# Transformer layers, gated linear attention and routed experts on one NeuronCore

A Trainium2 kernel in raw Bass, and a series of changes to it. Each change is traced through the code, then its result is given.

The kernel keeps the residual activations of all sequences in `x_sb` and runs three parts in turn: four transformer layers, a gated linear-attention block and a layer of eight experts. In the transformer each step attends over one group of G = 4 sequences while it runs the feed-forward of the step before, with a first step, a `Fori` body and a last step. PE writes matmul results into PSUM banks, ScalarE and VectorE empty them, Pool does the gathers and bias additions, and SP issues the plain loads. Within a part, every order across engines is an explicit semaphore: `mm_ready` and `mm_taken` count the uses of each bank, `link` chains dependent VectorE instructions, and counters such as `consts_in` and `ln1_done` mark loads and finished tiles.

## The inputs

The reference program's inputs, by name, type and shape:

~~~text
x: int32 [32, 128]
L0_tok_tok_emb: float32 [50257, 256]
L0_tok_pos_emb: float32 [256, 256]
L0_tok_wq: float32 [4, 256, 256]
L0_tok_wk: float32 [4, 256, 256]
L0_tok_wv: float32 [4, 256, 256]
L0_tok_w_proj: float32 [4, 256, 256]
L0_tok_b_proj: float32 [4, 256]
L0_tok_ln1_w: float32 [4, 256]
L0_tok_ln1_b: float32 [4, 256]
L0_tok_ln2_w: float32 [4, 256]
L0_tok_ln2_b: float32 [4, 256]
L0_tok_w1: float32 [4, 256, 1024]
L0_tok_b1: float32 [4, 1024]
L0_tok_w2: float32 [4, 1024, 256]
L0_tok_b2: float32 [4, 256]
L0_attn_W_in: float32 [256, 256]
L0_attn_b_in: float32 [256]
L0_attn_W_qkva: float32 [2048, 256]
L0_attn_b_qkva: float32 [2048]
L0_attn_W_y: float32 [256, 512]
L0_attn_b_y: float32 [256]
L0_attn_W_out: float32 [256, 256]
L0_attn_b_out: float32 [256]
L0_attn_h0_re: float32 [8, 32, 32]
L0_attn_h0_im: float32 [8, 32, 32]
L0_ffn_Wr: float32 [256, 8]
L0_ffn_W1: float32 [8, 256, 1024]
L0_ffn_W2: float32 [8, 1024, 256]
~~~

## The kernel

This version passes the check below. Parts that the changes do not touch are left out, as marked.

~~~python
from contextlib import ExitStack
import concourse.bass as bass
from concourse import mybir
F32 = mybir.dt.float32
BF16 = mybir.dt.bfloat16
I32 = mybir.dt.int32
U32 = mybir.dt.uint32
ALU = mybir.AluOpType
ACT = mybir.ActivationFunctionType
AX = mybir.AxisListType
P = 128
B, T, D = 32, 128, 256
KC = D // P
LAYERS, HEADS = 4, 16
HD = D // HEADS
HV = HD + 1
FF = 4 * D
FC = FF // P
G = 4
STEPS_L = B // G
STEPS = LAYERS * STEPS_L
GT = G * T
UNITS = 4 * G
EPS = 1e-5
MASKED = -1e30
RSQRT_MAGIC = 0x5F3759DF
# ... lines 27 to 31 left out
    def __init__(self, kind, i):
        self.kind, self.i = kind, i
# ... lines 34 to 47 left out
NBANK = 3
GATHERS = 4
def bank_of(step, name, idx):
# ... lines 51 to 59 left out
    return bank, firsts + (step.i - 1) * per + before
def norm_group(dve, link, x_sb, g, dst, done, small):
    stats, means, rstd, scratch, varc = small
    for t in range(G):
        last = dve.bn_stats(stats[:, t, :], x_sb[:, g * G + t, :])
    link(last)
    rs, sc, va, mean = rstd[:, :, 0], scratch[:, :, 0], varc[:, :, 0], means[:, :, 0]
    dve.tensor_tensor(mean, stats[:, :, 1], stats[:, :, 4], ALU.add)
    dve.tensor_tensor(sc, stats[:, :, 1], stats[:, :, 4], ALU.subtract)
    link(dve.tensor_tensor(va, stats[:, :, 2], stats[:, :, 5], ALU.add))
    dve.tensor_scalar(mean, mean, 0.5, None, ALU.mult)
    link(dve.scalar_tensor_tensor(sc, sc, 0.25, sc, ALU.mult, ALU.mult))
    link(dve.scalar_tensor_tensor(va, va, 1.0 / D, sc, ALU.mult, ALU.add))
    link(dve.tensor_scalar(va, va, EPS, None, ALU.add))
    link(dve.tensor_scalar(sc.bitcast(I32), va.bitcast(I32), 1, None, ALU.logical_shift_right))
    link(dve.tensor_scalar(rs.bitcast(I32), sc.bitcast(I32), -1.0, float(RSQRT_MAGIC), ALU.mult, ALU.add))
    for _ in range(3):
        link(dve.scalar_tensor_tensor(sc, rs, -0.5, rs, ALU.mult, ALU.mult))
        link(dve.tensor_tensor(sc, sc, va, ALU.mult))
        link(dve.scalar_tensor_tensor(rs, sc, 1.5, rs, ALU.add, ALU.mult))
    for t in range(G):
        last = dve.tensor_scalar(dst[:, t, :], x_sb[:, g * G + t, :], means[:, t, :], rstd[:, t, :],
                                 ALU.subtract, ALU.mult)
    last.then_inc(done, 1)
def transformer(nc, ctx, x_sb, ins, consts):
    def sb(name, shape, dt=F32):
        return ctx.enter_context(nc.sbuf_tensor(name, shape, dt))
    def sem(name):
        return ctx.enter_context(nc.semaphore(name))
# ... lines 89 to 92 left out
    w2 = sb("w2", [P, FC, D])
    ln1 = sb("ln1", [P, 2 * KC])
    ln2 = sb("ln2", [P, 2 * KC])
    b1 = sb("b1", [P, FC])
    bproj = sb("bproj", [P, D])
    b2 = sb("b2", [P, D])
    idx = sb("idx", [P, B], I32)
    pos = sb("pos", [P, D])
    xhat1 = sb("xhat1", [P, G, D])
    xhat2 = sb("xhat2", [P, G, D])
    stats = sb("stats", [P, G, 6])
    means = sb("means", [P, G, 1])
    rstd = sb("rstd", [P, G, 1])
# ... lines 106 to 120 left out
    def bank(name):
        return ctx.enter_context(nc.psum_tensor(name, [P, 512], F32))
# ... lines 123 to 129 left out
    embedded = sem("embedded")
    attn_w_in = sem("attn_w_in")
    ffn_w_in = sem("ffn_w_in")
    mm_ready = [sem(f"mm_ready{n}") for n in range(NBANK)]
    mm_taken = [sem(f"mm_taken{n}") for n in range(NBANK)]
    ones_set = sem("ones_set")
    ln1_done = sem("ln1_done")
    ln2_done = sem("ln2_done")
    bproj_added = sem("bproj_added")
    b2_added = sem("b2_added")
    scores_ready = sem("scores_ready")
    scores_taken = sem("scores_taken")
    probs_ready = sem("probs_ready")
    probsT_ready = sem("probsT_ready")
    probsT_taken = sem("probsT_taken")
    pv_done = sem("pv_done")
    ctx_taken = sem("ctx_taken")
    dve_chain = sem("dve_chain")
    N_ATTN_W, N_FFN_W, N_CONST = 6, 5, 5
    x_tok = ins["tok_emb"]
    block = ctx.enter_context(nc.Block())
    def layer_of(i):
        return i // STEPS_L
    def group(i):
        return i % STEPS_L
    @block.sync
    def _(sp):
        sp.dma_start(idx[:, :], ins["idxT"]).then_inc(idx_in, 16)
        sp.dma_start(pos[:, :], ins["pos_emb"][0:T, :]).then_inc(idx_in, 16)
        sp.dma_start(ident[:, :], ins["ident"]).then_inc(consts_in, 16)
        sp.dma_start(ident16[:, :], ins["ident16"]).then_inc(consts_in, 16)
        sp.dma_start(causal[:, 0, :], ins["causal"]).then_inc(consts_in, 16)
        sp.dma_start(causal[:, 1, :], ins["causal"]).then_inc(consts_in, 16)
        sp.dma_start(half_masks[:, :], ins["half_masks"]).then_inc(consts_in, 16)
        def row_bcast(name, l):
            return ins[name][bass.ds(l, 1), :].to_broadcast([P, D])
        def load_attn(l):
            for n, w in enumerate(("wq", "wk", "wv")):
                sp.dma_start(wqkv[:, :, n * D:(n + 1) * D],
# ... lines 169 to 193 left out
    def _(pool):
        pool.memset(v1[:, :, :, HD:HV].rearrange("p g h o -> p (g h) o"), 1.0).then_inc(ones_set, 1)
        pool.wait_ge(idx_in, 32)
        def gather(b, n):
            pool.indirect_dma_start(out=x_sb[:, b, :], out_offset=None, in_=x_tok[:, :],
                                    in_offset=bass.IndirectOffsetOnAxis(ap=idx[:, b:b + 1], axis=0)
                                    ).then_inc(rows_in[n], 16)
        def add_pos(b, n):
            pool.wait_ge(rows_in[n], 16 * (b // GATHERS + 1))
            pool.tensor_tensor(x_sb[:, b, :], x_sb[:, b, :], pos[:, :], ALU.add).then_inc(embedded, 1)
        for b in range(GATHERS):
            gather(b, b)
        for b in range(B):
            add_pos(b, b % GATHERS)
            if b + GATHERS < B:
                gather(b + GATHERS, b % GATHERS)
        def bproj_add(i):
            xg = x_sb[:, bass.ds(group(i) * G, G), :]
            pool.wait_ge(attn_w_in, 16 * N_ATTN_W * (layer_of(i) + 1))
            pool.wait_ge(ln1_done, i + 1)
            pool.tensor_tensor(xg, xg, bproj[:, :].unsqueeze(1).to_broadcast([P, G, D]), ALU.add).then_inc(bproj_added, 1)
        def b2_add(i):
            xg = x_sb[:, bass.ds(group(i) * G, G), :]
            pool.wait_ge(ffn_w_in, 16 * N_FFN_W * (layer_of(i) + 1))
            pool.wait_ge(ln2_done, i + 1)
            pool.tensor_tensor(xg, xg, b2[:, :].unsqueeze(1).to_broadcast([P, G, D]), ALU.add).then_inc(b2_added, 1)
        bproj_add(0)
        with pool.Fori(1, STEPS) as i:
            b2_add(i - 1)
            bproj_add(i)
        b2_add(STEPS - 1)
    @block.tensor
    def _(pe):
        def open_bank(step, name, idx):
            n, before = bank_of(step, name, idx)
            at_least(pe, mm_taken[n], before)
            return ps_mm[n], mm_ready[n]
# ... lines 231 to 238 left out
        def taken(step, name, idx):
            n, before = bank_of(step, name, idx)
            pe.wait_ge(mm_taken[n], before + 1)
        def qkv(step):
            i = step.i
            pe.wait_ge(attn_w_in, 16 * N_ATTN_W * (layer_of(i) + 1))
            taken(step, "T1", 1)
            for w, name in enumerate(("Q", "K")):
# ... lines 247 to 259 left out
        def scores(step, u):
            i, t, q = step.i, u // 4, u % 4
            ps = ps_scores[u % 2]
            pe.matmul(ps[:, :], ident16[:, :], causal[:, :, :], start=True, stop=False)
            rows = slice(32 * q, 32 * q + 32)
            for m in range(KC):
                mm = pe.matmul(ps[:, m * 2 * T:(m + 1) * 2 * T], qT[rows, m, t * T:(t + 1) * T],
                               kT[rows, m, :, t * T:(t + 1) * T], start=False, stop=(m == KC - 1))
            mm.then_inc(scores_ready, 1)
# ... lines 269 to 284 left out
        def turn_ctx(step, t):
            ps, ready = open_bank(step, "CT", t)
            pe.wait_ge(ctx_taken, G * step.i + t + 1)
            for c in range(KC):
                mm = pe.transpose(ps[:, c * T:(c + 1) * T], ctx_sb[:, t % 2, c * P:(c + 1) * P], ident[:, :])
            mm.then_inc(ready, 1)
        def project(step, t):
            ps, ready = open_bank(step, "PJ", t)
            taken(step, "CT", t)
            for c in range(KC):
                mm = pe.matmul(ps[:, 0:D], ctxT[:, t % 2, c, :], wproj[:, c, :], start=(c == 0), stop=(c == KC - 1))
            mm.then_inc(ready, 1)
        def ffn_piece(step, u):
            i = step.i
            if u < FC:
                ps, ready = open_bank(step, "F1", u)
                if u == 0:
                    pe.wait_ge(ffn_w_in, 16 * N_FFN_W * (layer_of(i - 1) + 1))
                    taken(step, "T2", 1)
                for c in range(KC):
                    mm = pe.matmul(ps[:, :], w1[:, c, u * P:(u + 1) * P], x2T[:, c, :], start=(c == 0), stop=(c == KC - 1))
                mm.then_inc(ready, 1)
                return
            t, half = (u - FC) // 2, u % 2
            if half == 0:
                open_bank(step, "F2", t)
                if t == 0:
                    taken(step, "F1", FC - 1)
            n, _ = bank_of(step, "F2", t)
            for f in range(4 * half, 4 * half + 4):
                mm = pe.matmul(ps_mm[n][:, 0:D], hidT[:, f, t * T:(t + 1) * T], w2[:, f, :],
                               start=(f == 0), stop=(f == FC - 1))
            if half == 1:
                mm.then_inc(mm_ready[n], 1)
        def run(step):
            i, attn, ffn = step.i, step.kind != "last", step.kind != "first"
            if attn:
                turn(step, "T1", xhat1, (ln1_done, i + 1))
                qkv(step)
            if ffn:
                turn(step, "T2", xhat2, (ln2_done, i))
            if attn:
                taken(step, "Q", 1)
                taken(step, "K", 1)
                scores(step, 0)
                scores(step, 1)
                taken(step, "V", 1)
            for u in range(UNITS):
                if ffn:
                    ffn_piece(step, u)
                if attn:
                    turn_probs(step, u)
                    if u + 2 < UNITS:
                        scores(step, u + 2)
                    if u >= 1:
                        values(step, u - 1)
                    if u >= 6 and u % 4 == 2:
                        turn_ctx(step, (u - 6) // 4)
                    if u >= 7 and u % 4 == 3:
                        project(step, (u - 7) // 4)
            if attn:
                values(step, UNITS - 1)
                turn_ctx(step, G - 1)
                project(step, G - 1)
        pe.wait_ge(consts_in, 16 * N_CONST)
        run(Step("first", 0))
        with pe.Fori(1, STEPS) as i:
            run(Step("body", i))
        run(Step("last", STEPS))
    @block.scalar
    def _(act):
        def take(step, name, idx):
            n, before = bank_of(step, name, idx)
            act.wait_ge(mm_ready[n], before + 1)
            return ps_mm[n], mm_taken[n]
        def scale_turned(step, name, ln, dst):
            for c in range(KC):
                ps, taken = take(step, name, c)
                act.activation(dst[:, c, :], ps[:, :], ACT.Identity, bias=ln[:, KC + c:KC + c + 1],
                               scale=ln[:, c:c + 1]).then_inc(taken, 1)
        def keys(step):
            for m in range(KC):
                ps, taken = take(step, "K", m)
                act.activation(kT[:, m, 0, :], ps[:, :], ACT.Copy, scale=half_masks[:, 0:1])
                act.activation(kT[:, m, 1, :], ps[:, :], ACT.Copy, scale=half_masks[:, 1:2]).then_inc(taken, 1)
        def exps(step, u):
            i = step.i
            act.wait_ge(scores_taken, UNITS * i + u + 1)
            act.activation(probs[:, u % 2, :], shifted[:, u % 2, :], ACT.Exp, scale=float(D) ** -0.5).then_inc(probs_ready, 1)
        def take_probsT(step, u):
            i = step.i
# ... lines 376 to 380 left out
        def hidden(step, c):
            ps, taken = take(step, "F1", c)
            act.activation(hidT[:, c, :], ps[:, :], ACT.Relu, bias=b1[:, c:c + 1]).then_inc(taken, 1)
        def run(step):
            i, attn, ffn = step.i, step.kind != "last", step.kind != "first"
            if attn:
                act.wait_ge(attn_w_in, 16 * N_ATTN_W * (layer_of(i) + 1))
                scale_turned(step, "T1", ln1, x1T)
                keys(step)
            if ffn:
                act.wait_ge(ffn_w_in, 16 * N_FFN_W * (layer_of(i - 1) + 1))
                scale_turned(step, "T2", ln2, x2T)
            if attn:
                exps(step, 0)
            for u in range(UNITS):
                if ffn and u < FC:
                    hidden(step, u)
                if attn:
                    if u + 1 < UNITS:
                        exps(step, u + 1)
                    take_probsT(step, u)
                    if u >= 6 and u % 4 == 2:
                        take_ctx(step, (u - 6) // 4)
            if attn:
                take_ctx(step, G - 1)
        act.wait_ge(consts_in, 16 * N_CONST)
        run(Step("first", 0))
        with act.Fori(1, STEPS) as i:
            run(Step("body", i))
        run(Step("last", STEPS))
    LINKS_STEP = 2 * 16 + UNITS + G
    @block.vector
    def _(dve):
        links, before_step = [0], [0]
        def link(ins):
            links[0] += 1
            ins.then_inc(dve_chain, 1)
            dve.wait_ge(dve_chain, before_step[0] + links[0])
        def take(step, name, idx):
            n, before = bank_of(step, name, idx)
            dve.wait_ge(mm_ready[n], before + 1)
            return ps_mm[n], mm_taken[n]
        def norm(i, dst, done):
            norm_group(dve, link, x_sb, group(i), dst, done, (stats, means, rstd, scratch, varc))
        def norm1(i, rows):
            dve.wait_ge(embedded, rows)
            norm(i, xhat1, ln1_done)
        def norm2(step):
            n, per = (len(step_uses("body")) - 1) % NBANK, len(step_uses("body")) // NBANK
            firsts = sum(1 for at, use in enumerate(step_uses("first")) if use and at % NBANK == n)
            dve.wait_ge(mm_taken[n], firsts + (step.i - 1) * per)
            norm(step.i - 1, xhat2, ln2_done)
        def softmax_shift(step, u):
# ... lines 434 to 438 left out
            dve.tensor_tensor(shifted[:, u % 2, :].rearrange("p (h s) -> p h s", h=4), ps,
                              mx.unsqueeze(2).to_broadcast([P, 4, T]), ALU.subtract).then_inc(scores_taken, 1)
        def take_context(step, t):
            i = step.i
            dve.wait_ge(pv_done, UNITS * i + 4 * t + 4)
            ps = ps_ctx[:, 0:HEADS * HV].rearrange("p (h v) -> p h v", v=HV)
            link(dve.reciprocal(rsum[:, :], ps[:, :, HD]))
            dve.tensor_tensor(ctx_sb[:, t % 2, :].rearrange("p (h v) -> p h v", v=HD), ps[:, :, 0:HD],
                              rsum[:, :].unsqueeze(2).to_broadcast([P, HEADS, HD]), ALU.mult).then_inc(ctx_taken, 1)
        def add_projection(step, t):
            xt = x_sb[:, group(step.i) * G + t, :]
            ps, taken = take(step, "PJ", t)
            if t == 0:
                dve.wait_ge(bproj_added, step.i + 1)
            dve.tensor_tensor(xt, ps[:, 0:D], xt, ALU.add).then_inc(taken, 1)
        def add_ffn(step, t):
            xt = x_sb[:, group(step.i - 1) * G + t, :]
            ps, taken = take(step, "F2", t)
            if t == 0:
                dve.wait_ge(b2_added, step.i)
            dve.tensor_tensor(xt, ps[:, 0:D], xt, ALU.add).then_inc(taken, 1)
        def run(step):
            i, attn, ffn = step.i, step.kind != "last", step.kind != "first"
            if attn:
                for m in range(KC):
                    ps, taken = take(step, "Q", m)
                    dve.tensor_copy(qT[:, m, :], ps[:, :]).then_inc(taken, 1)
            if ffn:
                norm2(step)
            if attn:
                for n in range(2):
                    ps, taken = take(step, "V", n)
                    dve.tensor_copy(v1[:, 2 * n:2 * n + 2, :, 0:HD].rearrange("p t h v -> p (t h) v"),
                                    ps[:, :].rearrange("p (h v) -> p h v", v=HD)).then_inc(taken, 1)
                softmax_shift(step, 0)
            for u in range(UNITS):
                if attn:
                    if u + 1 < UNITS:
                        softmax_shift(step, u + 1)
                    if u >= 5 and u % 4 == 1:
                        take_context(step, (u - 5) // 4)
                    if u >= 8 and u % 4 == 0:
                        add_projection(step, (u - 8) // 4)
                    if u == 9:
                        norm1(i + 1, 2 * G if step.kind == "first" else B)
                if ffn and u >= FC and u % 2 == 1:
                    add_ffn(step, (u - FC) // 2)
            if attn:
                add_projection(step, G - 2)
                take_context(step, G - 1)
                add_projection(step, G - 1)
        norm1(0, G)
        run(Step("first", 0))
        head, links[0] = links[0], 0
        with dve.Fori(1, STEPS) as i:
            before_step[0] = head + (i - 1) * LINKS_STEP
            run(Step("body", i))
        assert links[0] == LINKS_STEP
        before_step[0], links[0] = head + (STEPS - 1) * LINKS_STEP, 0
        run(Step("last", STEPS))
class Banks:
    def __init__(self, nc, ctx, tag, uses, n=8):
        self.ps = [ctx.enter_context(nc.psum_tensor(f"ps_{tag}{k}", [P, 512], F32)) for k in range(n)]
        self.ready = [ctx.enter_context(nc.semaphore(f"{tag}_ready{k}")) for k in range(n)]
        self.taken = [ctx.enter_context(nc.semaphore(f"{tag}_taken{k}")) for k in range(n)]
# ... lines 504 to 506 left out
    def count(self, use, r):
        k = self.at[use]
        return k % self.n, r * self.per[k % self.n] + k // self.n
LA_HEADS, LA_D = 8, 32
LEVELS = [1, 2, 4, 8, 16, 32, 64]
MASK_LEVELS = 5
COMPS = ["are", "aim", "kre", "kim", "qre", "qim"]
TILES = LA_HEADS // 2
LA_ROUNDS = B // G
def linear_attention(nc, ctx, x_sb, ins, consts):
    def sb(name, shape, dt=F32):
        return ctx.enter_context(nc.sbuf_tensor(name, shape, dt))
    def sem(name):
        return ctx.enter_context(nc.semaphore(name))
# ... lines 521 to 523 left out
    w_comp = sb("w_comp", [P, KC, len(COMPS) * D])
    w_v = sb("w_v", [P, KC, 2 * D])
    w_y = sb("w_y", [P, 2 * KC, D])
    w_out = sb("w_out", [P, KC, D])
    h0 = sb("h0", [P, TILES, 2 * LA_D])
    bias_cols = sb("bias_cols", [P, 2 * len(COMPS) + 2 * KC])
    v_bias = sb("v_bias", [P, 2 * D])
    out_bias = sb("out_bias", [P, D])
    level_masks = sb("level_masks", [P, MASK_LEVELS, T // 2], U32)
    stats = sb("la_stats", [P, G, 6])
    means = sb("la_means", [P, G, 1])
    rstd = sb("la_rstd", [P, G, 1])
    scratch = sb("la_scratch", [P, G, 1])
# ... lines 537 to 543 left out
    yT = arena2[:, :].rearrange("p (c t) -> p c t", c=2 * KC)
    arena3 = sb("arena3", [P, 2 * N2])
    xhat = arena3[:, 0:N2].rearrange("p (g d) -> p g d", g=G)
    xT = arena3[:, N2:2 * N2].rearrange("p (c t) -> p c t", c=KC)
    y_sb = arena3[:, :].rearrange("p (g d) -> p g d", g=G)
    uT = sb("uT", [P, KC, GT])
    decay = sb("decay", [P, N2])
    neg_qim = sb("neg_qim", [P, N2])
    q12 = sb("q12", [P, 2, TILES, GT])
    k12 = sb("k12", [P, TILES, GT])
    totals = sb("totals", [P, 2 * TILES * GT])
    v_sb = sb("v_sb", [P, G, LA_HEADS, 3 * LA_D])
    def total(m):
# ... lines 557 to 561 left out
    uses += [("D", h, pair) for h in range(LA_HEADS) for pair in range(2)]
    uses += [("S", m, h) for m in LEVELS for h in range(LA_HEADS)]
    uses += [("Y", g) for g in range(G)] + [("YT", g) for g in range(G)]
    uses += [("Z", m) for m in range(KC)] + [("O", g) for g in range(G)]
    banks = Banks(nc, ctx, "la", uses)
    weights_in = sem("la_weights_in")
    ln_done = sem("la_ln_done")
    bias_added = sem("la_bias_added")
    mag_ready = sem("mag_ready")
    root_ready = sem("root_ready")
    decay_ready = sem("decay_ready")
    q_ready = sem("q_ready")
    k_ready = sem("k_ready")
    negq_ready = sem("negq_ready")
    decay_stacked = sem("decay_stacked")
# ... lines 577 to 585 left out
    N_W = 10
    N_TOTALS = len(LEVELS) - 1
# ... lines 588 to 591 left out
    def _(sp):
# ... lines 593 to 597 left out
        sp.dma_start(h0[:, :, :], ins["la_h0"]).then_inc(weights_in, 16)
        sp.dma_start(bias_cols[:, :], ins["la_bias_cols"]).then_inc(weights_in, 16)
        sp.dma_start(v_bias[:, :], ins["la_v_bias"].to_broadcast([P, 2 * D])).then_inc(weights_in, 16)
        sp.dma_start(out_bias[:, :], ins["la_out_bias"].to_broadcast([P, D])).then_inc(weights_in, 16)
        sp.dma_start(level_masks[:, :, :], ins["la_masks"]).then_inc(weights_in, 16)
        def stack(dst, src, imaginary, done):
            src = src.rearrange("p (c t) -> p c t", c=KC)
            for j in range(4):
                rows = 64 * (j % 2) + 32 * imaginary
                sp.dma_start(dst[rows:rows + 32, j // 2:TILES:2, :], src[32 * j:32 * j + 32, :, :]).then_inc(done, 16)
        with sp.Fori(0, LA_ROUNDS) as r:
            sp.wait_ge(decay_ready, r + 1)
# ... lines 610 to 621 left out
    def _(pe):
        pe.wait_ge(weights_in, 16 * N_W)
        with pe.Fori(0, LA_ROUNDS) as r:
            def open_bank(use):
                n, before = banks.count(use, r)
                pe.wait_ge(banks.taken[n], before + 1)
                return banks.ps[n], banks.ready[n]
            def taken(use):
                n, before = banks.count(use, r)
                pe.wait_ge(banks.taken[n], before + 2)
# ... lines 632 to 643 left out
                    mm = pe.matmul(ps[:, :], w_in[:, c, m * P:(m + 1) * P], xT[:, c, :], start=(c == 0), stop=(c == KC - 1))
                mm.then_inc(ready, 1)
            for n, comp in enumerate(COMPS):
                for m in range(KC):
                    ps, ready = open_bank((comp, m))
                    if n == 0 and m == 0:
                        taken(("U", KC - 1))
                    for c in range(KC):
                        mm = pe.matmul(ps[:, :], w_comp[:, c, n * D + m * P:n * D + (m + 1) * P], uT[:, c, :],
                                       start=(c == 0), stop=(c == KC - 1))
                    mm.then_inc(ready, 1)
            for g in range(G):
                ps, ready = open_bank(("V", g))
# ... lines 657 to 670 left out
            for n, m in enumerate(LEVELS):
                for h in range(LA_HEADS):
                    rows, c = slice(64 * (h % 2), 64 * (h % 2) + 64), h // 2
                    ps, ready = open_bank(("S", m, h))
                    if h % 2 == 0:
                        pe.wait_ge(q_scaled, (TILES * (len(LEVELS) + 1)) * r + TILES * n + c + 1)
                        if n > 0:
                            pe.wait_ge(k_scaled, (TILES * (len(LEVELS) - 1)) * r + TILES * (n - 1) + c + 1)
                    for g in range(G):
                        tok = slice(g * T, (g + 1) * T)
                        right = q12[rows, :, c, tok].rearrange("p i (n s m) -> p i n s m", s=2, m=m)[:, :, :, 1, :]
                        mm = pe.matmul(ps[:, g * T:(g + 1) * T], k12[rows, c, tok], right, start=True, stop=True)
                    mm.then_inc(ready, 1)
            pe.wait_ge(q_scaled, (TILES * (len(LEVELS) + 1)) * (r + 1))
            taken(("S", LEVELS[MASK_LEVELS - 1], LA_HEADS - 1))
            for g in range(G):
# ... lines 687 to 712 left out
                for c in range(2 * KC):
                    mm = pe.matmul(ps[:, :], w_y[:, c, m * P:(m + 1) * P], yT[:, c, :], start=(c == 0), stop=(c == 2 * KC - 1))
                mm.then_inc(ready, 1)
            for g in range(G):
                ps, ready = open_bank(("O", g))
                if g == 0:
                    taken(("Z", KC - 1))
                for c in range(KC):
                    mm = pe.matmul(ps[:, 0:D], uT[:, c, g * T:(g + 1) * T], w_out[:, c, :], start=(c == 0), stop=(c == KC - 1))
                mm.then_inc(ready, 1)
    @block.scalar
    def _(act):
        act.wait_ge(weights_in, 16 * N_W)
        with act.Fori(0, LA_ROUNDS) as r:
            def take(use):
                n, before = banks.count(use, r)
                act.wait_ge(banks.ready[n], before + 1)
                return banks.ps[n], banks.taken[n]
            def gated(name, first):
                for m in range(KC):
                    ps, taken = take((name, m))
                    col = 2 * len(COMPS) + first + m
                    act.activation(uT[:, m, :], ps[:, :], ACT.Silu, bias=bias_cols[:, col:col + 1]).then_inc(taken, 1)
            for c in range(KC):
                ps, taken = take(("T", c))
                act.activation(xT[:, c, :], ps[:, :], ACT.Copy).then_inc(taken, 1)
            gated("U", 0)
            for n, comp in enumerate(COMPS):
                for m in range(KC):
                    ps, taken = take((comp, m))
                    act.activation(raw[comp][:, m * GT:(m + 1) * GT], ps[:, :], ACT.Identity,
                                   bias=bias_cols[:, KC * n + m:KC * n + m + 1]).then_inc(taken, 1)
            act.wait_ge(mag_ready, r + 1)
            act.activation(tmp[3], tmp[2], ACT.Sqrt).then_inc(root_ready, 1)
            act.wait_ge(q_ready, r + 1)
            act.activation(neg_qim[:, :], raw["qim"], ACT.Copy, scale=-1.0).then_inc(negq_ready, 1)
            for m in LEVELS[MASK_LEVELS:]:
                for h in range(LA_HEADS):
                    ps, taken = take(("S", m, h))
                    src = ps[:, :].rearrange("p (g i t) -> p g i t", g=G, i=2)
                    for b in range(T // (2 * m)):
                        rows = slice(2 * m * b, 2 * m * b + m)
                        last = act.activation(s_all[rows, h, :, :, 2 * m * b + m:2 * m * (b + 1)],
                                              src[rows, :, :, m * b:m * (b + 1)], ACT.Copy)
                    last.then_inc(taken, 1)
            for g in range(G):
                ps, taken = take(("Y", g))
                act.activation(y_sb[:, g, :], ps[:, :], ACT.Copy).then_inc(taken, 1)
            for g in range(G):
                ps, taken = take(("YT", g))
                act.activation(yT[:, :, g * T:(g + 1) * T], ps[:, :].rearrange("p (c t) -> p c t", c=2 * KC),
                               ACT.Copy).then_inc(taken, 1)
            gated("Z", KC)
    @block.gpsimd
    def _(pool):
        pool.wait_ge(weights_in, 16 * N_W)
        with pool.Fori(0, LA_ROUNDS) as r:
            xg = x_sb[:, bass.ds(r * G, G), :]
            pool.wait_ge(ln_done, r + 1)
            pool.tensor_tensor(xg, xg, out_bias[:, :].unsqueeze(1).to_broadcast([P, G, D]), ALU.add).then_inc(bias_added, 1)
            pool.wait_ge(decay_stacked, 16 * 8 * (r + 1))
            for n, m in enumerate(LEVELS[:-1]):
                pairs = total(m).rearrange("p (n s) -> p n s", s=2)
                if n > 0:
                    pool.wait_ge(totals_ready, N_TOTALS * r + n)
                pool.tensor_tensor(total(2 * m), pairs[:, :, 0], pairs[:, :, 1], ALU.mult).then_inc(totals_ready, 1)
            pool.wait_ge(totals_ready, N_TOTALS * (r + 1))
            for n, m in enumerate(LEVELS[:-1]):
                for c in range(TILES):
                    k, before = banks.count(("S", m, 2 * c + 1), r)
                    pool.wait_ge(banks.ready[k], before + 1)
                    left = blocks(k12[:, c, :], m)[:, :, 0, :]
                    nb = GT // (2 * m)
                    right_total = total(m).rearrange("p (c n s) -> p c n s", c=TILES, s=2)[:, c, :, 1]
                    pool.tensor_tensor(left, left, right_total.unsqueeze(2).to_broadcast([P, nb, m]),
                                       ALU.mult).then_inc(k_scaled, 1)
    @block.vector
    def _(dve):
        dve.wait_ge(weights_in, 16 * N_W)
        for n in range(8):
            dve.sem_inc(banks.taken[n], 1)
        links = [0]
        LINKS = 16 + 8 + 2 * len(LEVELS) + 2
        with dve.Fori(0, LA_ROUNDS) as r:
            def link(ins):
                links[0] += 1
                ins.then_inc(chain, 1)
                dve.wait_ge(chain, r * LINKS + links[0])
            def take(use):
                n, before = banks.count(use, r)
                dve.wait_ge(banks.ready[n], before + 1)
                return banks.ps[n], banks.taken[n]
            norm_group(dve, link, x_sb, r, xhat, ln_done, (stats, means, rstd, scratch, varc))
            n, before = banks.count(("aim", 1), r)
            dve.wait_ge(banks.taken[n], before + 2)
            mag2 = tmp[2]
            dve.tensor_tensor(tmp[0], raw["are"], raw["are"], ALU.mult)
            link(dve.tensor_tensor(tmp[1], raw["aim"], raw["aim"], ALU.mult))
            dve.tensor_tensor(mag2, tmp[0], tmp[1], ALU.add).then_inc(mag_ready, 1)
            dve.wait_ge(mag_ready, r + 1)
            link(dve.tensor_scalar(tmp[0], mag2, 1.0, None, ALU.add))
# ... lines 814 to 823 left out
            for m in LEVELS:
# ... lines 825 to 836 left out
                link(dve.tensor_tensor(right(raw["aim"]), part(2), part(3), ALU.add))
            def turn_by_phase(re, im, sign, done):
                dve.tensor_tensor(tmp[0], raw[re], raw["are"], ALU.mult)
                dve.tensor_tensor(tmp[1], raw[im], raw["aim"], ALU.mult)
                dve.tensor_tensor(tmp[2], raw[im], raw["are"], ALU.mult)
                link(dve.tensor_tensor(tmp[3], raw[re], raw["aim"], ALU.mult))
                dve.tensor_tensor(raw[re], tmp[0], tmp[1], ALU.subtract if sign > 0 else ALU.add)
                dve.tensor_tensor(raw[im], tmp[2], tmp[3], ALU.add if sign > 0 else ALU.subtract).then_inc(done, 1)
                dve.wait_ge(done, r + 1)
            n, before = banks.count(("kim", 1), r)
            dve.wait_ge(banks.taken[n], before + 2)
# ... lines 848 to 851 left out
            for g in range(G):
# ... lines 853 to 856 left out
                dve.scalar_tensor_tensor(v_sb[:, g, :, 0:LA_D], src[:, :, LA_D:2 * LA_D], -1.0,
                                         bias[:, :, LA_D:2 * LA_D], ALU.mult, ALU.subtract).then_inc(v_ready, 1)
                dve.wait_ge(v_ready, G * r + g + 1)
                dve.sem_inc(taken, 1)
            def scale_queries(n, c):
                if n == 0:
# ... lines 863 to 866 left out
                    one = total(1).rearrange("p (c t) -> p c t", c=TILES)[:, c, :]
                    dve.tensor_tensor(q, q, one.unsqueeze(1).to_broadcast([P, 2, GT]), ALU.mult).then_inc(q_scaled, 1)
                    return
                m = LEVELS[n - 1]
# ... lines 871 to 874 left out
                for i in range(2):
                    q = blocks(q12[:, i, c, :], m)[:, :, 1, :]
                    left_total = total(m).rearrange("p (c n s) -> p c n s", c=TILES, s=2)[:, c, :, 0]
                    last = dve.tensor_tensor(q, q, left_total.unsqueeze(2).to_broadcast([P, nb, m]), ALU.mult)
                last.then_inc(q_scaled, 1)
            for c in range(TILES):
                for h in (2 * c, 2 * c + 1):
                    for pair in range(2):
                        ps, taken = take(("D", h, pair))
                        dst = s_all[:, h, 2 * pair:2 * pair + 2, :, :].rearrange("p g i t -> p (g i) t")
                        dve.tensor_tensor(dst, ps[:, :].rearrange("p (n t) -> p n t", n=4),
                                          ident[:, :].unsqueeze(1).to_broadcast([P, 4, T]), ALU.mult).then_inc(taken, 1)
                scale_queries(0, c)
            for n, m in enumerate(LEVELS):
# ... lines 889 to 893 left out
                        ps, taken = take(("S", m, h))
                        dve.sem_inc(passed, 1)
                        dst = s_all[:, h].rearrange("p g i (n s m) -> p (g i) n s m", s=2, m=m)[:, :, :, 1, :]
                        mask = level_masks[:, n, :].rearrange("p (n m) -> p n m", m=m)
                        dve.copy_predicated(dst, mask.unsqueeze(1).to_broadcast([P, 2 * G, T // (2 * m), m]),
                                            ps[:, :].rearrange("p (a n m) -> p a n m", a=2 * G, m=m)).then_inc(taken, 1)
            dve.wait_ge(bias_added, r + 1)
            for g in range(G):
                xt = x_sb[:, r * G + g, :]
                ps, taken = take(("O", g))
                dve.tensor_tensor(xt, ps[:, 0:D], xt, ALU.add).then_inc(taken, 1)
        assert links[0] == LINKS, links[0]
EXPERTS, CAP = 8, B * T // 8
SLOTS = EXPERTS * CAP
CG = CAP // P
def experts(nc, ctx, x_sb, ins, consts, out):
    def sb(name, shape, dt=F32):
        return ctx.enter_context(nc.sbuf_tensor(name, shape, dt))
    def sem(name):
        return ctx.enter_context(nc.semaphore(name))
    ident = consts[0]
    slots_in = nc.dram_tensor("slots_in", [2 * SLOTS, D], F32, kind="Internal").ap()
    slots_out = nc.dram_tensor("slots_out", [SLOTS, D], F32, kind="Internal").ap()
# ... lines 917 to 971 left out
    ps_T = [ctx.enter_context(nc.psum_tensor(f"ps_rT{n}", [P, 512], F32)) for n in range(KC)]
    ps_r = ctx.enter_context(nc.psum_tensor("ps_r", [P, 512], F32))
    N_W = 5
    ROUNDS = B // G
# ... lines 976 to 1017 left out
    def _(pool):
        pool.memset(zeros[:, :], 0.0).then_inc(zeros_set, 1)
        pool.wait_ge(zeroed, 16 * 8)
        pool.wait_ge(slots_ready, 1)
        for b in range(B):
            pool.indirect_dma_start(out=slots_in[:, :], out_offset=bass.IndirectOffsetOnAxis(ap=slot_to[:, b:b + 1], axis=0),
                                    in_=xn[:, b, :], in_offset=None).then_inc(scattered, 16)
        for par in range(2):
            pool.wait_ge(y_stored[par], 16 * (EXPERTS // 2 + 1))
        pool.wait_ge(scattered, 16 * B)
        for b in range(B):
            if b >= GATHERS:
                pool.wait_ge(combined, b - GATHERS + 1)
            pool.indirect_dma_start(out=xn[:, b, :], out_offset=None, in_=slots_out[:, :],
                                    in_offset=bass.IndirectOffsetOnAxis(ap=slot_from[:, b:b + 1], axis=0)
                                    ).then_inc(gathered[b % GATHERS], 16)
# ... lines 1034 to 1054 left out
            def open_bank(use):
                n, before_ = banks.count(use, r)
                pe.wait_ge(banks.taken[n], before_ + 1)
                return banks.ps[n], banks.ready[n]
            def taken(use):
                n, before_ = banks.count(use, r)
                pe.wait_ge(banks.taken[n], before_ + 2)
# ... lines 1062 to 1086 left out
    def _(act):
        with act.Fori(0, ROUNDS) as r:
            act.wait_ge(rT_ready, r + 1)
            for c in range(KC):
                last = act.activation(xnT[:, c, :], ps_T[c][:, :], ACT.Copy)
            last.then_inc(rT_taken, 1)
        act.wait_ge(shifted_ready, 1)
        act.activation(expd[:, :, :], expd[:, :, :], ACT.Exp).then_inc(exp_ready, 1)
        with act.Fori(0, EXPERTS // 2) as r:
            def take(use):
                n, before_ = banks.count(use, r)
                act.wait_ge(banks.ready[n], before_ + 1)
                return banks.ps[n], banks.taken[n]
            for par in range(2):
                for c in range(KC):
                    ps, taken = take(("T", par, c))
                    act.activation(rowsT[:, par, c, :], ps[:, :], ACT.Copy).then_inc(taken, 1)
                for f in range(FC):
                    ps, taken = take(("F1", par, f))
                    act.activation(hidT[:, par, f, :], ps[:, :], ACT.Relu).then_inc(taken, 1)
    @block.vector
    def _(dve):
# ... lines 1109 to 1116 left out
        def link(ins):
            links[0] += 1
            ins.then_inc(chain, 1)
            dve.wait_ge(chain, base[0] + links[0])
# ... lines 1121 to 1134 left out
        link(dve.tensor_reduce(top[:, :], logits[:, :, :], AX.X, ALU.max))
        dve.tensor_tensor(expd[:, :, :], logits[:, :, :], wide(top[:, :]), ALU.subtract).then_inc(shifted_ready, 1)
        link(dve.tensor_tensor(hit[:, :, :], logits[:, :, :], wide(top[:, :]), ALU.is_equal))
        link(dve.tensor_tensor(hit[:, :, :], hit[:, :, :], order, ALU.mult))
        link(dve.tensor_reduce(first[:, :], hit[:, :, :], AX.X, ALU.max))
        dve.tensor_tensor(chosen[:, :, :], order, wide(first[:, :]), ALU.is_equal).then_inc(chosen_ready, 1)
        dve.wait_ge(exp_ready, 1)
        link(dve.tensor_reduce(weight[:, :], expd[:, :, :], AX.X, ALU.add))
        link(dve.reciprocal(weight[:, :], weight[:, :]))
# ... lines 1144 to 1172 left out
        for b in range(B):
            dve.wait_ge(gathered[b % GATHERS], 16 * (b // GATHERS + 1))
            dve.scalar_tensor_tensor(x_sb[:, b, :], xn[:, b, :], weight[:, b:b + 1], x_sb[:, b, :], ALU.mult,
                                     ALU.add).then_inc(combined, 1)
def program(nc, ins, outs):
    with ExitStack() as ctx:
        def sb(name, shape, dt=F32):
            return ctx.enter_context(nc.sbuf_tensor(name, shape, dt))
        x_sb = sb("x_sb", [P, B, D])
        ident = sb("ident", [P, P])
        ident16 = sb("ident16", [P, P], BF16)
        causal = sb("causal", [P, 2, 2 * T], BF16)
        half_masks = sb("half_masks", [P, 2])
        with ExitStack() as part:
            transformer(nc, part, x_sb, ins, (ident, ident16, causal, half_masks))
        with ExitStack() as part:
            linear_attention(nc, part, x_sb, ins, (ident,))
        with ExitStack() as part:
            experts(nc, part, x_sb, ins, (ident,), outs[0])
_OUTS = [((B, T, D), "float32")]
def lay_out(inputs):
    import ml_dtypes
    import numpy as np
    def tok(name):
        return np.ascontiguousarray(inputs["L0_tok_" + name])
    def cols(a):
        return a.reshape(a.shape[0], -1, P).transpose(0, 2, 1)
    a = {"idxT": np.asarray(inputs["x"]).T, "tok_emb": tok("tok_emb"), "pos_emb": tok("pos_emb")}
    for name in ("wq", "wk", "wv", "w_proj", "w1", "w2", "b_proj", "b2"):
        a[name] = tok(name)
    a["b1_cols"] = cols(tok("b1"))
    a["ln1_cols"] = np.concatenate([cols(tok("ln1_w")), cols(tok("ln1_b"))], axis=2)
    a["ln2_cols"] = np.concatenate([cols(tok("ln2_w")), cols(tok("ln2_b"))], axis=2)
    row = np.arange(P)
    a["ident"] = np.eye(P, dtype=np.float32)
    a["ident16"] = np.eye(P).astype(ml_dtypes.bfloat16)
    mask = np.where(row[None, :] > row[:, None], MASKED, 0.0)
    a["causal"] = np.concatenate([mask, mask], axis=1).astype(ml_dtypes.bfloat16)
    even = (row % (2 * HD) < HD)
    a["half_masks"] = np.stack([even, ~even], axis=1).astype(np.float32)
    def la(name):
        return np.asarray(inputs["L0_attn_" + name])
    a["la_w_in"] = la("W_in").T
    parts = la("W_qkva").reshape(D, 4, 2, D)
# ... lines 1217 to 1246 left out
def kernel(**inputs):
# ... lines 1248 to 1253 left out
    for name, a in lay_out(inputs).items():
        arrays[f"in_{name}_dram"] = a
        ins[name] = nc.dram_tensor(f"in_{name}_dram", a.shape, _mybir.dt.from_np(a.dtype), kind="ExternalInput").ap()
    outs = [nc.dram_tensor(f"out_{i}_dram", shape, _mybir.dt.from_np(_np.dtype(dtype)), kind="ExternalOutput").ap()
# ... lines 1258 to 1262 left out
~~~

## The check

Each version is built for the chip and then run in the instruction-level simulator with its race detector on. The run must end, and the outputs must be finite and agree with the reference within bounds. A version can fail by a data race (a PSUM bank conflict among them), a semaphore race, a deadlock, NaN or inf, wrong values, a read of memory that it has not written, or a refusal by the build. The simulator fills memory that was never written with NaN and refuses most reads of bytes that still belong to an earlier tile.

## Change 1, to the kernel above

~~~diff
--- before.py
+++ after.py
@@ -96,6 +96,7 @@
     b1 = sb("b1", [P, FC])
     bproj = sb("bproj", [P, D])
     b2 = sb("b2", [P, D])
+    causal32 = sb("causal32", [P, T])
     idx = sb("idx", [P, B], I32)
     pos = sb("pos", [P, D])
     xhat1 = sb("xhat1", [P, G, D])
@@ -133,6 +134,7 @@
     mm_ready = [sem(f"mm_ready{n}") for n in range(NBANK)]
     mm_taken = [sem(f"mm_taken{n}") for n in range(NBANK)]
     ones_set = sem("ones_set")
+    masks_cast = sem("masks_cast")
     ln1_done = sem("ln1_done")
     ln2_done = sem("ln2_done")
     bproj_added = sem("bproj_added")
@@ -145,7 +147,7 @@
     pv_done = sem("pv_done")
     ctx_taken = sem("ctx_taken")
     dve_chain = sem("dve_chain")
-    N_ATTN_W, N_FFN_W, N_CONST = 6, 5, 5
+    N_ATTN_W, N_FFN_W, N_CONST = 6, 5, 3
     x_tok = ins["tok_emb"]
     block = ctx.enter_context(nc.Block())
     def layer_of(i):
@@ -157,9 +159,7 @@
         sp.dma_start(idx[:, :], ins["idxT"]).then_inc(idx_in, 16)
         sp.dma_start(pos[:, :], ins["pos_emb"][0:T, :]).then_inc(idx_in, 16)
         sp.dma_start(ident[:, :], ins["ident"]).then_inc(consts_in, 16)
-        sp.dma_start(ident16[:, :], ins["ident16"]).then_inc(consts_in, 16)
-        sp.dma_start(causal[:, 0, :], ins["causal"]).then_inc(consts_in, 16)
-        sp.dma_start(causal[:, 1, :], ins["causal"]).then_inc(consts_in, 16)
+        sp.dma_start(causal32[:, :], ins["causal"]).then_inc(consts_in, 16)
         sp.dma_start(half_masks[:, :], ins["half_masks"]).then_inc(consts_in, 16)
         def row_bcast(name, l):
             return ins[name][bass.ds(l, 1), :].to_broadcast([P, D])
@@ -347,6 +347,8 @@
                 turn_ctx(step, G - 1)
                 project(step, G - 1)
         pe.wait_ge(consts_in, 16 * N_CONST)
+        pe.wait_ge(masks_cast, 1)
+        pe.wait_ge(ones_set, 1)
         run(Step("first", 0))
         with pe.Fori(1, STEPS) as i:
             run(Step("body", i))
@@ -487,6 +489,9 @@
                 add_projection(step, G - 2)
                 take_context(step, G - 1)
                 add_projection(step, G - 1)
+        dve.wait_ge(consts_in, 16 * N_CONST)
+        dve.tensor_copy(ident16[:, :], ident[:, :])
+        dve.tensor_copy(causal[:, :, :], causal32[:, :].unsqueeze(1).to_broadcast([P, 4, T])).then_inc(masks_cast, 1)
         norm1(0, G)
         run(Step("first", 0))
         head, links[0] = links[0], 0
@@ -1181,7 +1186,7 @@
         x_sb = sb("x_sb", [P, B, D])
         ident = sb("ident", [P, P])
         ident16 = sb("ident16", [P, P], BF16)
-        causal = sb("causal", [P, 2, 2 * T], BF16)
+        causal = sb("causal", [P, 4, T], BF16)
         half_masks = sb("half_masks", [P, 2])
         with ExitStack() as part:
             transformer(nc, part, x_sb, ins, (ident, ident16, causal, half_masks))
@@ -1191,7 +1196,6 @@
             experts(nc, part, x_sb, ins, (ident,), outs[0])
 _OUTS = [((B, T, D), "float32")]
 def lay_out(inputs):
-    import ml_dtypes
     import numpy as np
     def tok(name):
         return np.ascontiguousarray(inputs["L0_tok_" + name])
@@ -1205,9 +1209,7 @@
     a["ln2_cols"] = np.concatenate([cols(tok("ln2_w")), cols(tok("ln2_b"))], axis=2)
     row = np.arange(P)
     a["ident"] = np.eye(P, dtype=np.float32)
-    a["ident16"] = np.eye(P).astype(ml_dtypes.bfloat16)
-    mask = np.where(row[None, :] > row[:, None], MASKED, 0.0)
-    a["causal"] = np.concatenate([mask, mask], axis=1).astype(ml_dtypes.bfloat16)
+    a["causal"] = np.where(row[None, :] > row[:, None], MASKED, 0.0).astype(np.float32)
     even = (row % (2 * HD) < HD)
     a["half_masks"] = np.stack([even, ~even], axis=1).astype(np.float32)
     def la(name):
~~~

The change loads one float32 mask into `causal32`, builds `ident16` and a four-block `causal` by VectorE copies, lowers `N_CONST` to 3, and makes PE wait on `masks_cast` and `ones_set`. Two things are to be checked: whether `16 * N_CONST` equals what the remaining loads add to `consts_in`, and whether `masks_cast` reaching 1 means that both `ident16` and `causal` are written.

In `block.sync` the constant loads that carry `.then_inc(consts_in, 16)` are now those of `ident`, `causal32` and `half_masks`. They add 48, and `16 * N_CONST` is 16 × 3 = 48 in the waits of PE, ScalarE and VectorE. Each wait stands at the full total, so it can be met, and it passes only when all three tiles have landed.

After its wait VectorE issues `dve.tensor_copy(ident16[:, :], ident[:, :])` and then the copy into `causal[:, :, :]`, which carries `.then_inc(masks_cast, 1)`. The Trainium skill (PSUM — Partial Sum Buffer) states that VectorE's queue is strict FIFO. Both copies stream through the same pipe in that order, so completion of the second means that the first is written too, and `pe.wait_ge(masks_cast, 1)` covers both tiles.

Neither copy needs PE, and `ones_set` comes from a `pool.memset` that stands before Pool's first wait, so no circle forms. The 4 × 128 columns of `causal` match the 512 columns that `scores` writes.

Verdict: it passes the check.

Result: the version passed the check.

## Change 2, on top of change 1

~~~diff
--- before.py
+++ after.py
@@ -347,8 +347,6 @@
                 turn_ctx(step, G - 1)
                 project(step, G - 1)
         pe.wait_ge(consts_in, 16 * N_CONST)
-        pe.wait_ge(masks_cast, 1)
-        pe.wait_ge(ones_set, 1)
         run(Step("first", 0))
         with pe.Fori(1, STEPS) as i:
             run(Step("body", i))
~~~

The change removes PE's two waits before its first step, on `masks_cast` and on `ones_set`, and leaves the wait on `consts_in`. Two things are to be checked: whether PE's first reads of `ident16` and `causal` are ordered after the VectorE copies by some other wait, and whether its first read of the ones column of `v1` is ordered after the `pool.memset`.

The first printed reads of `ident16` and `causal` are in `scores(step, 0)`. Ahead of it PE executes `taken(step, "Q", 1)`, a wait on `mm_taken[n]` for `before + 1`. The increment that completes this count hangs on VectorE's `dve.tensor_copy(qT[:, m, :], ps[:, :])` at m = 1. VectorE's program order is the two mask copies, `norm1(0, G)`, then the `qT` copies, and its queue is strict FIFO. When PE passes, both mask copies are finished.

The `pool.memset` of the ones column stands before every `add_pos`, and `norm1(0, G)` waits for `embedded` at 4, that is for four completed adds. The Trainium skill (GPSIMD Engine Reference) says that an instruction completes when all eight cores are done, and that a core starts the next instruction once its share of the last is finished. Every core's part of the memset therefore precedes that count. The `qT` copy follows `norm1`, so the same `Q` wait carries this order to PE, and `values(step, u - 1)` is first called later, at u = 1.

Verdict: it passes the check.

Result: the version passed the check.

## Change 3, to the kernel above

~~~diff
--- before.py
+++ after.py
@@ -145,7 +145,7 @@
     pv_done = sem("pv_done")
     ctx_taken = sem("ctx_taken")
     dve_chain = sem("dve_chain")
-    N_ATTN_W, N_FFN_W, N_CONST = 6, 5, 5
+    N_ATTN_W, N_FFN_W, N_CONST = 6, 5, 3
     x_tok = ins["tok_emb"]
     block = ctx.enter_context(nc.Block())
     def layer_of(i):
~~~

The change lowers `N_CONST` from 5 to 3, so that PE and ScalarE wait for 48 on `consts_in`, while the constant loads stay as they are. Two things are to be checked: whether `ident`, `ident16` and `causal` have landed in full before PE reads them, and whether `half_masks` has landed in full before `keys` uses it as a scale.

Five loads carry `.then_inc(consts_in, 16)`: `ident`, `ident16`, `causal[:, 0, :]`, `causal[:, 1, :]` and `half_masks`, 80 in all, issued with no wait between them. PE's wait before `run` is now for 48. The Trainium skill (DMA: Bandwidth & Descriptors) states that up to 16 engines finish one DMA independently, that completion is not FIFO per issuing engine, and that DMAs in flight on a shared semaphore fill each other's count. So 48 can be the first three loads, or `ident`, `ident16` and `half_masks`, or parts of all five. In the last case PE can read an `ident` that has not landed in full. PE's wait does not say which loads it has seen, which is a semaphore race.

ScalarE waits for the same 48, and `keys` then reads `half_masks[:, 0:1]` as its scale. Even completion in issue order would make 48 the first three loads, and `half_masks` is the fifth. That is a second fault of the same origin; PE's wait is already ambiguous when it passes, before any constant is read.

Verdict: it fails with a semaphore race.

Result: the version failed with a semaphore race.

~~~text
SemaphoreRace: PE (I-348) waits for semaphore $100 consts_in >= 48, which can be met by SP (I-54) (incremented it to 16), SP (I-55) (incremented it to 32), SP (I-56) (incremented it to 48) and also by SP (I-56) (incremented it to 48), SP (I-57) (incremented it to 64), SP (I-58) (incremented it to 80): on hardware the wait may pass after either.
~~~
